# A change to a kernel

A Trainium2 kernel in raw Bass. Each change is traced through the code before it is run; then its result is given, and at the end why.

## The inputs

From the reference program:

~~~python
kernel_name = 'mk_recurrent_d1_jaxref_r8_4167d1'
~~~

The reference program's inputs, by name, type and shape:

~~~text
L0_attn_x: float32 [2, 1024, 128]
L0_attn_W_qkv: float32 [4, 128, 3072]
L0_attn_W_r: float32 [4, 128, 1024]
L0_attn_W_o: float32 [4, 1024, 128]
L0_attn_u: float32 [16, 64]
L0_attn_v: float32 [16, 64]
L0_attn_ln1_g: float32 [4, 128]
L0_attn_ln1_b: float32 [4, 128]
L0_attn_W_ff1: float32 [4, 128, 512]
L0_attn_b_ff1: float32 [4, 512]
L0_attn_W_ff2: float32 [4, 512, 128]
L0_attn_b_ff2: float32 [4, 128]
L0_attn_ln2_g: float32 [4, 128]
L0_attn_ln2_b: float32 [4, 128]
L0_ffn_w_router: float32 [8, 128]
L0_ffn_w_up: float32 [8, 512, 128]
L0_ffn_b_up: float32 [8, 512]
L0_ffn_w_down: float32 [8, 128, 512]
L0_ffn_b_down: float32 [8, 128]
~~~

## The kernel

This version passes the check below. Parts that the changes do not touch are left out, as marked.

~~~python
from contextlib import ExitStack
import concourse.bass as bass
from concourse import mybir
LAYERS, BATCH, SEQ, D, HEADS, DH, FF = 4, 2, 1024, 128, 16, 64, 512
EXPERTS, UP = 8, 512
PAIRS = HEADS // 2
# ... lines 7 to 16 stand in the diff
    f32r = mybir.dt.float32r
    ALU = mybir.AluOpType
    ACT = mybir.ActivationFunctionType
    AX = mybir.AxisListType.X
    SCALE = DH ** -0.5
    EPS = 1e-5
    ctx = ExitStack()
    with ctx:
        def sb(name, shape, dt=f32):
            return ctx.enter_context(nc.sbuf_tensor(name, shape, dt))
        def sem(name):
            return ctx.enter_context(nc.semaphore(name))
# ... lines 29 to 32 left out
        c_dram = nc.dram_tensor("c_scratch", [HEADS, 2, SEQ], f32).ap()
        rowsum_dram = nc.dram_tensor("rowsum_scratch", [PAIRS, 2, SEQ], f32).ap()
# ... lines 35 to 40 left out
        hT = sb("hT", [D, SEQ])
        h_hi = sb("h_hi", [D, SEQ], f32r)
        h_lo = sb("h_lo", [D, SEQ], f32r)
        big = sb("big", [128, 8 * SEQ])
# ... lines 45 to 50 left out
        q1 = sb("q1", [128, 2, 2, SEQ], f32r)
        q2 = sb("q2", [128, 2, 2, SEQ], f32r)
        k1 = sb("k1", [128, 2, 2, SEQ], f32r)
        k2 = sb("k2", [128, 2, 2, SEQ], f32r)
        qm = sb("qm", [128, 2, SEQ], f32r)
        kq_hi = sb("kq_hi", [128, 2, SEQ], f32r)
        kq_lo = sb("kq_lo", [128, 2, SEQ], f32r)
        v_slot = sb("v_slot", [128, 2, KT, 128])
# ... lines 59 to 65 stand in the diff
        rc_hi = sb("rc_hi", [128, 128], f32r)
        rc_lo = sb("rc_lo", [128, 128], f32r)
        rrow = sb("rrow", [2 * HEADS, SEQ], f32r)
# ... lines 69 to 71 left out
        rs_l = sb("rs_l", [128, 4])
# ... lines 73 to 80 stand in the diff
        lg = sb("lg", [128, 16, EXPERTS])
        w_rt = sb("w_rt", [D, EXPERTS])
        tie = sb("tie", [128, EXPERTS, EXPERTS])
        rt1 = sb("rt1", [128, 16, EXPERTS])
# ... lines 85 to 91 stand in the diff
        xT = flat_acc[:, 0:SEQ]
        yT = flat_probs[:, 0:SEQ].rearrange("p (t n) -> p t n", n=128)
        xn = big[:, 0:TOK]
        gacc = big[:, TOK:2 * TOK]
        gate_b = [big[:, TOK * (2 + i):TOK * (3 + i)] for i in range(2)]
# ... lines 97 to 104 left out
        bank = [ctx.enter_context(nc.psum_tensor(f"bank{i}", [128, HALF], f32)) for i in range(4)]
        mxp = ctx.enter_context(nc.psum_tensor("mxp", [128, 2, HALF], f32))
        pv = ctx.enter_context(nc.psum_tensor("pv", [128, HALF], f32))
        pj = ctx.enter_context(nc.psum_tensor("pj", [128, HALF], f32))
        acc_bank = [pv, pj]
        consts = sem("consts_loaded")
        ready0 = sem("constants_ready")
        seeded = sem("semaphores_seeded")
        x_in = sem("x_loaded")
        ln_t, ln_var, ln_rs, ln_y, ln_b, ln_out = (sem(s) for s in (
            "ln_transposed", "ln_variance", "ln_rstd", "ln_normalised", "ln_back", "ln_out"))
        dve_chain, act_chain = sem("dve_chain"), sem("act_chain")
        xn_out = sem("xn_stored")
        lg_done, route_ln, route_ex, route_g, route_tr, route_cp, route_out = (sem(s) for s in (
            "logits", "route_sub", "route_exp", "route_gates", "route_transposed", "route_copied", "route_stored"))
        e_in = [sem("expert_loaded0"), sem("expert_loaded1")]
# ... lines 121 to 135 stand in the diff
        add_done = [sem("sum_added0"), sem("sum_added1")]
        pv_ev, sum_mm, sum_cp, sum_out = sem("pv_evacuated"), sem("sum_mm"), sem("sum_copied"), sem("sums_stored")
        rc_in, rc_chain, rc_done, rrow_in = sem("sums_loaded"), sem("rc_chain"), sem("rc_done"), sem("rc_rows")
# ... lines 139 to 146 stand in the diff
        @block.sync
        def _(sp):
            for s, k in SEEDS:
                sp.sem_inc(s, k)
            sp.sem_inc(seeded, 1)
# ... lines 152 to 155 left out
            sp.dma_start(st_rT, a["rT"]).then_inc(consts, 16)
# ... lines 157 to 166 left out
            with sp.Fori(0, EXPERTS // 2) as ep:
                for s in range(2):
# ... lines 169 to 173 left out
                    sp.dma_start(gate_b[s], route_dram[bass.ds(e, 1), :].broadcast_to([128, TOK])).then_inc(e_in[s], 16)
# ... lines 175 to 179 left out
            def load_w(m, l, p):
                sp.wait_ge(w_split, m + 1)
                sp.wait_ge(seeded, 1)
                sp.dma_start(w_raw[:, 0:2, :], a["W_qkv"][l, :, 0:2 * SEQ].rearrange(
                    "d (t a n) -> d t a n", t=2, n=128)[:, :, p, :]).then_inc(wraw_in, 16)
# ... lines 185 to 266 stand in the diff
                    sp.dma_start(raw(rrow[0:HEADS, :]), raw(rc_hi[:, :])).then_inc(rrow_in, 16)
                    sp.dma_start(raw(rrow[HEADS:2 * HEADS, :]), raw(rc_lo[:, :])).then_inc(rrow_in, 16)
                sp.wait_ge(ln_out, 4 * b * LAYERS + 4 * LAYERS + 4)
                sp.dma_start(st_wv, a["xT"].rearrange("d (b n) -> d b n", b=BATCH)[:, b, :]).then_inc(fin_in, 16)
                sp.dma_start(st_wk, g_dram[b]).then_inc(fin_in, 16)
                sp.wait_ge(fin_done, 2 * b + 4)
                sp.dma_start(out_t.rearrange("d (b n) -> d b n", b=BATCH)[:, b, :], st_t0).then_inc(res_out, 16)
            sp.wait_ge(res_out, BATCH * 16 + 16)
        @block.tensor
        def _(pe):
            def ln(H, half):
                for i in range(4):
                    t = half * 4 + i
                    last = nc.tensor.transpose(mxp[:, half, i * 128:(i + 1) * 128], xT[:, t * 128:(t + 1) * 128], ident[:, :])
                last.then_inc(ln_t, 1)
            def ln_back(H, half):
                pe.wait_ge(ln_y, H + 1)
                for i in range(4):
                    last = nc.tensor.transpose(mxp[:, half, i * 128:(i + 1) * 128], yT[:, half * 4 + i, :], ident[:, :])
# ... lines 286 to 302 left out
            for t in range(16):
                last = nc.tensor.transpose(bank[t // 4][0:EXPERTS, (t % 4) * 128:(t % 4 + 1) * 128], lg[:, t, :], ident[:, :])
# ... lines 305 to 307 left out
            with pe.Fori(0, EXPERTS // 2) as ep:
                for s in range(2):
# ... lines 310 to 315 left out
                    def down(tc):
                        pe.wait_ge(mo_acc, e * 4 + tc + 7)
                        pe.wait_ge(gelu_done, (e * 4 + tc) * 4 + 8)
                        for f in range(4):
                            last = nc.tensor.matmul(acc_bank[tc % 2][:, :], e_dn[s][:, f, :], e_h[tc % 2][:, f, :],
                                                    start=(f == 0), stop=(f == 3))
                        last.then_inc(down_done, 1)
                    pe.wait_ge(e_in[s], ep * 64 + 64)
                    up(0)
                    for tc in range(4):
# ... lines 326 to 334 stand in the diff
                ops = [(w_hi, w, h_hi), (w_hi, w, h_lo), (w_lo, w, h_hi)]
                if kind == "k":
                    ops += [(w_hi, 2, r_hi), (w_hi, 2, r_lo), (w_lo, 2, r_hi)]
                for j, (wt, k, x) in enumerate(ops):
                    last = nc.tensor.matmul(pj[:, :], wt[:, k, :], x[:, cols], start=(j == 0), stop=(j == len(ops) - 1))
# ... lines 340 to 358 stand in the diff
                                 start=False, stop=True).then_inc(st_done, 1)
            def sums(n, half):
                for h in range(2):
# ... lines 362 to 424 stand in the diff
                            pe.wait_ge(v_ev, 16 * g + i - 3)
                        b_i = (i + 2) % 4
                        if i in (2, 3):
# ... lines 428 to 434 stand in the diff
                        max_tile(n0, 0, t)
                        t += 1
# ... lines 437 to 450 stand in the diff
                        if i < 2 * PAIRS:
                            if i >= 4:
                                pe.wait_ge(vec_norm, 2 * PAIRS * g + i - 3)
                            nc.tensor.matmul(bank[i % 4][:, :], sel[:, i // 2, :], rrow[:, (i % 2) * HALF:(i % 2 + 1) * HALF],
                                             start=True, stop=True).then_inc(bc_mm, 1)
                        if i >= 3:
                            o = i - 3
                            pe.wait_ge(vec_norm, 2 * PAIRS * g + o + 1)
                            last = nc.tensor.matmul(acc_bank[o % 2][:, :], w_o[:, o // 2, :],
                                                    vecT[:, o // 2, (o % 2) * HALF:(o % 2 + 1) * HALF],
# ... lines 461 to 467 left out
                    for half in range(2):
                        ln_back(H + half, half)
                        pe.wait_ge(ln_out, H + half + 1)
                        hs = slice(half * HALF, (half + 1) * HALF)
# ... lines 472 to 488 left out
        def _(act):
# ... lines 490 to 510 left out
            with act.Fori(0, EXPERTS // 2) as ep:
                for s in range(2):
                    e = ep * 2 + s
                    act.wait_ge(e_in[s], ep * 64 + 64)
                    for tc in range(4):
                        act.wait_ge(down_done, e * 4 + tc + 1)
                        for f in range(4):
                            act.wait_ge(up_done, (e * 4 + tc) * 4 + f + 1)
                            nc.scalar.activation(e_h[tc % 2][:, f, :], bank[f][:, :], ACT.Gelu,
                                                 bias=bias_e[:, s, f:f + 1]).then_inc(gelu_done, 1)
            act.wait_ge(mo_acc, 4 * EXPERTS + 8)
# ... lines 522 to 550 stand in the diff
                    act.wait_ge(sum_out, 32 * n + 1)
                nc.scalar.activation(srow[:, half * HALF:(half + 1) * HALF], pj[:, :], ACT.Copy).then_inc(sum_cp, 1)
            with act.Fori(0, BATCH) as b:
                with act.Fori(0, LAYERS) as l:
                    g = b * LAYERS + l
# ... lines 556 to 570 stand in the diff
                        if i >= 4 and c == 0:
                            act.wait_ge(v_out[t % 2], 64 * g + 16 * (t // 2))
                        nc.scalar.activation((st_t0, st_t1)[t % 2][:, c * HALF:(c + 1) * HALF], bank[(i + 2) % 4][:, :],
                                             ACT.Copy).then_inc(v_ev, 1)
# ... lines 575 to 585 stand in the diff
                        ln(H + half, half, None)
                    for half in range(2):
                        hs = slice(half * HALF, (half + 1) * HALF)
                        ln_finish(H + half, half, hT[:, hs], par[:, 0:1], par[:, 1:2])
                        for f in range(4):
                            act.wait_ge(f1_mm, 8 * g + 4 * half + f + 1)
                            nc.scalar.activation(hid[:, f, hs], bank[f][:, :], ACT.Relu, bias=par[:, 5 + f:6 + f])\
                                .then_inc(f1_act, 1)
                    for half in range(2):
                        hs = slice(half * HALF, (half + 1) * HALF)
# ... lines 596 to 599 left out
                    for half in range(2):
                        hs = slice(half * HALF, (half + 1) * HALF)
                        ln_finish(H + 2 + half, half, hT[:, hs], par[:, 2:3], par[:, 3:4])
        @block.vector
        def _(dve):
# ... lines 605 to 667 left out
            with dve.Fori(0, EXPERTS // 2) as ep:
                for s in range(2):
                    e = ep * 2 + s
                    dve.wait_ge(e_in[s], ep * 64 + 64)
                    for tc in range(4):
# ... lines 673 to 675 left out
                        nc.vector.scalar_tensor_tensor(e_tmp, acc_bank[tc % 2][:, :], bias_e[:, s, 4:5], gate_b[s][:, ts],
                                                       op0=ALU.add, op1=ALU.mult).then_inc(wc_chain, 1)
                        dve.wait_ge(wc_chain, e * 4 + tc + RC + 1)
                        nc.vector.tensor_tensor(gacc[:, ts], gacc[:, ts], e_tmp, ALU.add).then_inc(mo_acc, 1)
            dve.wait_ge(sig, 1)
            nc.vector.tensor_tensor(gacc, gacc, gate_b[0], ALU.mult).then_inc(gfin, 1)
            WC0 = RC + 4 * EXPERTS
            def lo_half(m, i):
                kq, c = i // 2, i % 2
                cs = slice(c * HALF, (c + 1) * HALF)
                dve.wait_ge(hi_done, 4 * m + i + 1)
# ... lines 687 to 715 stand in the diff
                        nc.vector.tensor_copy(ac, pr).then_inc(add_done[0], 1)
# ... lines 717 to 752 stand in the diff
                    nc.vector.tensor_copy(rc_hi[:, :], rc[:, :]).then_inc(rc_chain, 1)
                    dve.wait_ge(rc_chain, 2 * g + 2)
                    nc.vector.tensor_tensor(rc_lo[:, :], rc[:, :], rc_hi[:, :].bitcast(f32), ALU.subtract).then_inc(rc_done, 1)
                    dve.wait_ge(pv_ev, 2 * (n0 + PAIRS) + 1)
                    for i in range(2 * PAIRS):
                        v = vecT[:, i // 2, (i % 2) * HALF:(i % 2 + 1) * HALF]
                        dve.wait_ge(bc_mm, 2 * PAIRS * g + i + 1)
# ... lines 760 to 766 stand in the diff
                            ln(4 * g + 4 + 2 * k + half, half, None)
                dve.wait_ge(ln_out, 4 * b * LAYERS + 4 * LAYERS + 4)
                dve.wait_ge(fin_in, b * 32 + 32)
                nc.vector.tensor_tensor(st_t0, hT[:, :], st_wk, ALU.mult).then_inc(fin_done, 1)
                dve.wait_ge(fin_done, 2 * b + 3)
                nc.vector.tensor_tensor(st_t0, st_t0, st_wv, ALU.add).then_inc(fin_done, 1)
        @block.gpsimd
        def _(pool):
            pool.wait_ge(seeded, 1)
            pool.wait_ge(ready0, 3)
            def split_w(m):
                pool.wait_ge(wraw_in, 32 * m + 32)
                pool.wait_ge(proj, 4 * m + 1)
                nc.gpsimd.tensor_tensor(w_hi[:, :, :], w_raw[:, :, :], zeros[:, 0:384].rearrange("p (a n) -> p a n", a=3),
                                        ALU.add).then_inc(split_chain, 1)
# ... lines 782 to 792 stand in the diff
                        nc.gpsimd.tensor_tensor(ac, pr, zeros[:, :], ALU.add).then_inc(add_done[1], 1)
                    else:
                        pool.wait_ge(add_done[1], 16 * n + step + 2)
                        nc.gpsimd.tensor_tensor(ac, ac, pr, ALU.add).then_inc(add_done[1], 1)
                    if split2 and step == SPLIT_AT:
                        split_w(n + 2)
            with pool.Fori(0, BATCH) as b:
                with pool.Fori(0, LAYERS) as l:
# ... lines 801 to 811 stand in the diff
    ang = pos[:, None] * freq[None, :].astype(np.float32)
    return np.ascontiguousarray(np.concatenate([np.sin(ang), np.cos(ang)], axis=-1).T.astype(np.float32))
def kernel(**inputs):
# ... lines 815 to 820 left out
    sel = np.zeros((2 * HEADS, PAIRS, 128), np.float32)
# ... lines 822 to 851 left out
~~~

## The check

Each version is built for the chip and then run in the instruction-level simulator with its race detector on. The run must end, and the outputs must be finite and agree with the reference within bounds. A version can fail by a data race, a semaphore race, a deadlock, NaN or inf, wrong values, a read of memory that it has not written, or a refusal by the build. The simulator fills memory that was never written with NaN and refuses most reads of bytes that still belong to an earlier tile. The race detector takes semaphore waits and drains, with what follows from them, as order. Queue order serves between TensorE's matmuls and transposes, except in the row-tile case below; on another engine it does not order a compute instruction's write after an earlier compute instruction's read, whatever the distance. It also counts as data races, when nothing orders them, two engines on one PSUM bank and 32-partition quadrant, reads included; two matmuls from different row tiles of one tiling mode into one bank and quadrant; and two Pool instructions in which different Q7 cores both read or both write the same 16 partitions, the cores being counted from each operand's start partition. A wait on an engine's compute instruction covers its earlier compute instructions. Most reads of SBUF or PSUM bytes last written under another tensor's name are refused, padding included.

## Change 1, to the kernel above

~~~diff
--- before.py
+++ after.py
@@ -7,10 +7,13 @@
 KT = SEQ // 128
 HALF = 512
 TOK = BATCH * SEQ
-MX_TILES = 16
+MX_TILES = 32
 PROJ = [("k", 0), ("k", 1), ("q", 0), ("q", 1)]
-MX_AT = [0, 0, 0, 0, 0, 0, 1, 2, 1, 2, 1, 2, 1, 2, 2, 2]
-SPLIT_AT = 6
+PROJ_AT = {6: 0, 7: 1, 11: 2, 13: 3}
+MX_AT = [0, 0, 0, 2, 3, 2, 3, 2, 3, 2, 3, 2, 3, 2, 3, 2]
+SPLIT_AT = 3
+EXP0 = 64
+TAIL_AT = 1
 SUM_AT = 9
 def build(nc, a, out_t):
     f32 = mybir.dt.float32
@@ -59,7 +62,8 @@
         w_raw = sb("w_raw", [D, 3, 128])
         w_hi = sb("w_hi", [D, 3, 128], f32r)
         w_lo = sb("w_lo", [D, 3, 128], f32r)
-        mx = sb("mx", [128, 2, 2, 4])
+        mx = sb("mx", [128, 2, 2, 4, 2])
+        mx_all = sb("mx_all", [128, 2, 2, 4])
         m_hl = sb("m_hl", [128, 2, 2, 2, 4], f32r)
         srow = sb("srow", [128, SEQ])
         rc = sb("rc", [128, 128])
@@ -73,8 +77,7 @@
         rs_y = sb("rs_y", [128, 4])
         rs_t = sb("rs_t", [128, 3, 4])
         rstd = sb("rstd", [128, 4])
-        c_hi = sb("c_hi", [HEADS, SEQ], f32r)
-        c_lo = sb("c_lo", [HEADS, SEQ], f32r)
+        c_hl = sb("c_hl", [HEADS, 2, SEQ], f32r)
         wku = sb("wku", [D, HEADS])
         wrv = sb("wrv", [D, HEADS])
         bias_e = sb("bias_e", [128, 2, 5])
@@ -85,7 +88,7 @@
         rt2 = sb("rt2", [128, 16, EXPERTS])
         rt3 = sb("rt3", [128, 16])
         vecT = big[:, :].rearrange("p (a n) -> p a n", a=PAIRS)
-        st_wv, st_wk, st_wr, st_rT, st_u, st_v, st_t0, st_t1 = (big[:, SEQ * i:SEQ * (i + 1)] for i in range(8))
+        st_wv, st_rT, st_t0, st_t1, st_wk, st_wr, st_u, st_v = (big[:, SEQ * i:SEQ * (i + 1)] for i in range(8))
         hid = big[:, 0:4 * SEQ].rearrange("p (f n) -> p f n", f=4)
         flat_acc = acc[:, :, :, :].rearrange("p a b n -> p (a b n)")
         flat_probs = probs[:, :, :].rearrange("p a n -> p (a n)")
@@ -121,15 +124,15 @@
         up_done, gelu_done, down_done, mo_acc = (sem(s) for s in ("up_done", "gelu_done", "down_done", "expert_added"))
         sig, gfin, g_out = sem("sigmoid_done"), sem("gate_final"), sem("gate_stored")
         h_in = sem("h_loaded")
-        layer_in, weights_in = sem("stage_a_loaded"), sem("layer_weights_loaded")
+        cw_in, layer_in, weights_in = sem("c_weights_loaded"), sem("stage_a_loaded"), sem("layer_weights_loaded")
         hh_done, hl_done = sem("h_hi_done"), sem("h_lo_done")
         wc_done, wc_chain = sem("c_weights_done"), sem("c_weights_chain")
         c_mm, c_hi_done, c_lo_done, c_out = sem("c_mm"), sem("c_hi_done"), sem("c_lo_done"), sem("c_stored")
         v_mm, v_ev, v_out = sem("v_mm"), sem("v_evacuated"), [sem("v_stored0"), sem("v_stored1")]
         wraw_in, w_split, proj = sem("w_raw_loaded"), sem("w_split"), sem("projected")
         hi_done, lo_done = sem("proj_hi_done"), sem("proj_lo_done")
-        dup_k, dup_q, v_in = sem("k_tiles_written"), sem("q_tiles_written"), sem("v_slot_loaded")
-        m_chain, split_chain = sem("m_hi_done"), sem("w_hi_done")
+        max_tiles, score_tiles, v_in = sem("max_tiles_written"), sem("score_tiles_written"), [sem("v_slot_loaded0"), sem("v_slot_loaded1")]
+        m_chain, split_chain = sem("m_chain"), sem("w_hi_done")
         mx_mm, mx_red, m_split = sem("max_tile"), sem("max_reduced"), sem("max_split")
         m_row = [sem("m_rows0"), sem("m_rows1")]
         st_done, exp_done, pv_done = sem("scores"), sem("exps"), sem("pv_step")
@@ -139,8 +142,9 @@
         bc_mm, vec_norm, op_done, x1_done = sem("rc_broadcast"), sem("vec_normalised"), sem("out_projected"), sem("residual_done")
         f1_mm, f1_act, f2_mm, x2_done = sem("ff1_mm"), sem("ff1_act"), sem("ff2_mm"), sem("ff2_out")
         fin_in, fin_mul, fin_done, res_out = sem("final_loaded"), sem("final_mul"), sem("final_done"), sem("result_stored")
-        SEEDS = [(exp_done, 4), (pv_done, 2), (add_done[0], 2), (add_done[1], 2), (sum_cp, 1), (pv_ev, 1),
-                 (sum_mm, 3), (sum_out, 1), (dup_k, 1), (dup_q, 1), (mx_mm, 1), (mx_red, 1),
+        SEEDS = [(exp_done, EXP0 + 4), (pv_done, 2), (add_done[0], 2), (add_done[1], 2), (sum_cp, 1), (pv_ev, 1),
+                 (sum_mm, 3), (sum_out, 1), (max_tiles, 1), (score_tiles, 1), (mx_mm, 1), (mx_red, 2),
+                 (st_done, 1), (op_done, 1),
                  (proj, 1), (w_split, 1), (m_row[0], 1), (m_row[1], 1),
                  (mo_acc, 8), (gelu_done, 4), (down_done, 2), (fin_done, 2), (res_out, 16)]
         block = ctx.enter_context(nc.Block())
@@ -185,82 +189,97 @@
                 sp.dma_start(w_raw[:, 2, :], a["W_r"][l].rearrange("d (a n) -> d a n", n=128)[:, p, :]).then_inc(wraw_in, 16)
             def raw(x):
                 return x.bitcast(f32)
-            def k_tiles(m, p, s):
-                sp.wait_ge(lo_done, 4 * m + 2)
-                sp.wait_ge(sum_mm, 2 * m + 1)
+            def tiles(m, s, c_rows, v_free=None):
+                sp.wait_ge(lo_done, 4 * m + 4)
+                sp.wait_ge(mx_mm, 32 * m + 1)
                 for h in range(2):
-                    hi, lo = (raw(x[64 * h:64 * h + 64, 0, :]) for x in (kq_hi, kq_lo))
-                    sp.dma_start(raw(k1[0:64, s, h, :]), hi).then_inc(dup_k, 16)
-                    sp.dma_start(raw(k1[64:128, s, h, :]), lo).then_inc(dup_k, 16)
-                    sp.dma_start(raw(k2[0:64, s, h, :]), hi).then_inc(dup_k, 16)
-                    sp.dma_start(raw(k2[64:66, s, h, :]), c_dram[2 * p + h]).then_inc(dup_k, 16)
-            def q_tiles(m, s):
-                sp.wait_ge(lo_done, 4 * m + 4)
-                sp.wait_ge(mx_mm, 16 * m + 1)
+                    hs = slice(64 * h, 64 * h + 64)
+                    sp.dma_start(raw(k2[0:64, s, h, :]), raw(kq_hi[hs, 0, :])).then_inc(max_tiles, 16)
+                    sp.dma_start(raw(qm[0:64, h, :]), raw(kq_hi[hs, 1, :])).then_inc(max_tiles, 16)
+                    c_rows(h)
+                if v_free is not None:
+                    sp.wait_ge(pv_done, v_free)
                 for h in range(2):
-                    hi, lo = (raw(x[64 * h:64 * h + 64, 1, :]) for x in (kq_hi, kq_lo))
-                    sp.dma_start(raw(qm[0:64, h, :]), hi).then_inc(dup_q, 16)
-                    sp.dma_start(raw(q1[0:64, s, h, :]), hi).then_inc(dup_q, 16)
-                    sp.dma_start(raw(q1[64:128, s, h, :]), hi).then_inc(dup_q, 16)
-                    sp.dma_start(raw(q2[0:64, s, h, :]), lo).then_inc(dup_q, 16)
+                    hs = slice(64 * h, 64 * h + 64)
+                    sp.dma_start(raw(k1[0:64, s, h, :]), raw(kq_hi[hs, 0, :])).then_inc(score_tiles, 16)
+                    sp.dma_start(raw(k1[64:128, s, h, :]), raw(kq_lo[hs, 0, :])).then_inc(score_tiles, 16)
+                    sp.dma_start(raw(q1[0:64, s, h, :]), raw(kq_hi[hs, 1, :])).then_inc(score_tiles, 16)
+                    sp.dma_start(raw(q1[64:128, s, h, :]), raw(kq_hi[hs, 1, :])).then_inc(score_tiles, 16)
+                    sp.dma_start(raw(q2[0:64, s, h, :]), raw(kq_lo[hs, 1, :])).then_inc(score_tiles, 16)
             def load_v(g, m, p, s):
                 sp.dma_start(v_slot[:, s, :, :], v_dram.rearrange(
-                    "t k (a n) -> k t a n", n=128)[:, :, p, :]).then_inc(v_in, 16)
+                    "t k (a n) -> k t a n", n=128)[:, :, p, :]).then_inc(v_in[s], 16)
             def m_rows(m, s, half):
                 sp.wait_ge(m_split, 2 * m + half + 1)
                 for h in range(2):
                     for i in range(2):
                         sp.dma_start(raw(q2[66 + i:67 + i, s, h, half * HALF:(half + 1) * HALF]),
                                      raw(m_hl[:, half, h, i, :])).then_inc(m_row[half], 16)
-            def unit(g, l, p, s, prep, split2):
+            def store_sums(n, p):
+                sp.wait_ge(sum_cp, 2 * n + 3)
+                sp.wait_ge(seeded, 1)
+                for h in range(2):
+                    sp.dma_start(rowsum_dram.rearrange("a h n -> h a n")[h, p, :], srow[64 * h:64 * h + 1, :]).then_inc(sum_out, 16)
+            def unit(g, l, p, s, prev=True, proj2=True, nxt=True):
                 n = g * PAIRS + p
-                if split2:
+                if proj2:
                     load_w(n + 2, l, p + 2)
-                if prep:
-                    k_tiles(n + 1, p + 1, 1 - s)
-                    q_tiles(n + 1, 1 - s)
+                if nxt:
+                    sp.wait_ge(st_done, 32 * n + 1)
+                    tiles(n + 1, 1 - s, lambda h: sp.dma_start(
+                        raw(k2[64:66, 1 - s, h, :]), c_dram[2 * p + 2 + h]).then_inc(max_tiles, 16), 16 * n + 2)
                     load_v(g, n + 1, p + 1, 1 - s)
+                if prev:
+                    store_sums(n - 1, p - 1)
+                if nxt:
                     m_rows(n + 1, 1 - s, 0)
                     m_rows(n + 1, 1 - s, 1)
-                sp.wait_ge(sum_cp, 2 * n + 3)
-                for h in range(2):
-                    sp.dma_start(rowsum_dram.rearrange("a h n -> h a n")[h, p, :], srow[64 * h:64 * h + 1, :]).then_inc(sum_out, 16)
             with sp.Fori(0, BATCH) as b:
                 sp.wait_ge(res_out, 16 * b + 16)
                 sp.wait_ge(fin_done, 2 * b + 2)
                 sp.dma_start(hT[:, :], xn_dram[b]).then_inc(h_in, 16)
                 with sp.Fori(0, LAYERS) as l:
                     g = b * LAYERS + l
+                    load_w(g * PAIRS, l, 0)
+                    sp.wait_ge(op_done, 2 * g + 1)
+                    sp.dma_start(st_wk, a["W_qkv"][l, :, SEQ:2 * SEQ]).then_inc(cw_in, 16)
+                    sp.dma_start(st_u, a["u"].broadcast_to([128, SEQ])).then_inc(cw_in, 16)
+                    sp.dma_start(st_wr, a["W_r"][l]).then_inc(cw_in, 16)
+                    sp.dma_start(st_v, a["v"].broadcast_to([128, SEQ])).then_inc(cw_in, 16)
                     sp.wait_ge(ln_out, 4 * g + 4)
-                    load_w(g * PAIRS, l, 0)
-                    sp.dma_start(st_wk, a["W_qkv"][l, :, SEQ:2 * SEQ]).then_inc(layer_in, 16)
-                    sp.dma_start(st_wr, a["W_r"][l]).then_inc(layer_in, 16)
-                    sp.dma_start(st_u, a["u"].broadcast_to([128, SEQ])).then_inc(layer_in, 16)
-                    sp.dma_start(st_v, a["v"].broadcast_to([128, SEQ])).then_inc(layer_in, 16)
+                    sp.wait_ge(seeded, 1)
                     sp.dma_start(st_rT, a["rT"]).then_inc(layer_in, 16)
                     sp.dma_start(st_wv, a["W_qkv"][l, :, 2 * SEQ:3 * SEQ]).then_inc(layer_in, 16)
+                    load_w(g * PAIRS + 1, l, 1)
                     sp.dma_start(w_o[:, :, :], a["W_o"][l].rearrange("(a p) d -> p a d", p=128)).then_inc(weights_in, 16)
                     sp.dma_start(w_f1[:, :], a["W_ff1"][l]).then_inc(weights_in, 16)
                     sp.dma_start(w_f2[:, :, :], a["W_ff2"][l].rearrange("(c p) d -> p c d", p=128)).then_inc(weights_in, 16)
                     sp.dma_start(par[:, :], a["par"][l]).then_inc(weights_in, 16)
-                    load_w(g * PAIRS + 1, l, 1)
                     sp.wait_ge(c_lo_done, 2 * g + 2)
                     sp.wait_ge(c_hi_done, 2 * g + 2)
-                    sp.dma_start(c_dram[:, 0, :], raw(c_hi[:, :])).then_inc(c_out, 16)
-                    sp.dma_start(c_dram[:, 1, :], raw(c_lo[:, :])).then_inc(c_out, 16)
+                    def first_c(h):
+                        sp.dma_start(raw(k2[64:66, 0, h, :]), raw(c_hl[h:h + 1, :, :])).then_inc(max_tiles, 16)
+                    tiles(g * PAIRS, 0, first_c)
+                    sp.dma_start(c_dram[:, 0, :], raw(c_hl[:, 0, :])).then_inc(c_out, 16)
+                    sp.dma_start(c_dram[:, 1, :], raw(c_hl[:, 1, :])).then_inc(c_out, 16)
                     sp.wait_ge(c_out, 32 * g + 32)
-                    k_tiles(g * PAIRS, 0, 0)
-                    q_tiles(g * PAIRS, 0)
                     m_rows(g * PAIRS, 0, 0)
                     for i in range(2):
                         sp.wait_ge(v_out[i], 64 * g + 64)
                     load_v(g, g * PAIRS, 0, 0)
                     m_rows(g * PAIRS, 0, 1)
-                    with sp.Fori(0, PAIRS // 2 - 1) as j:
-                        unit(g, l, j * 2, 0, True, True)
-                        unit(g, l, j * 2 + 1, 1, True, True)
-                    unit(g, l, PAIRS - 2, 0, True, False)
-                    unit(g, l, PAIRS - 1, 1, False, False)
+                    with sp.Fori(0, 1) as p:
+                        unit(g, l, p, 0, prev=False)
+                    with sp.Fori(0, 2) as j:
+                        unit(g, l, j * 2 + 1, 1)
+                        unit(g, l, j * 2 + 2, 0)
+                    with sp.Fori(5, 6) as p:
+                        unit(g, l, p, 1)
+                    with sp.Fori(6, 7) as p:
+                        unit(g, l, p, 0, proj2=False)
+                    with sp.Fori(7, 8) as p:
+                        unit(g, l, p, 1, proj2=False, nxt=False)
+                    store_sums(g * PAIRS + 7, 7)
                     sp.wait_ge(sum_out, 32 * PAIRS * (g + 1) + 1)
                     sp.dma_start(rc[:, :], rowsum_dram.rearrange("a h (c n) -> (a h c) n", n=128)).then_inc(rc_in, 16)
                     sp.wait_ge(rc_done, g + 1)
@@ -326,9 +345,9 @@
                         if tc < 3:
                             up(tc + 1)
                         down(tc)
-            def project(m, i):
+            def project(m, i, after=(1, 2, 3)):
                 kind, c = PROJ[i]
-                if i:
+                if i in after:
                     pe.wait_ge(lo_done, 4 * m + i)
                 cols = slice(c * HALF, (c + 1) * HALF)
                 w = 1 if kind == "k" else 0
@@ -340,19 +359,18 @@
                 last.then_inc(proj, 1)
             def max_tile(m, s, t):
                 if t == 0:
-                    pe.wait_ge(dup_k, 128 * m + 129)
-                    pe.wait_ge(dup_q, 128 * m + 129)
-                half, h, j = t // 8, t // 4 % 2, t % 4
-                pe.wait_ge(mx_red, 16 * m + t + 1)
+                    pe.wait_ge(max_tiles, 96 * m + 97)
+                half, h, j, c = t // 16, t // 8 % 2, t // 2 % 4, t % 2
+                pe.wait_ge(mx_red, 32 * m + t + 1)
                 w = qm[0:66, h, half * HALF:(half + 1) * HALF].rearrange("p (q j) -> p j q", j=4)[:, j, :]
-                for c in range(2):
-                    last = nc.tensor.matmul(mxp[:, c, :], w, k2[0:66, s, h, c * HALF:(c + 1) * HALF], start=True, stop=True)
-                last.then_inc(mx_mm, 1)
+                nc.tensor.matmul(mxp[:, c, :], w, k2[0:66, s, h, c * HALF:(c + 1) * HALF],
+                                 start=True, stop=True).then_inc(mx_mm, 1)
             def scores(n, s, i):
                 half, kt, h = i // 16, i // 2 % 8, i % 2
                 if i % 16 == 0:
                     pe.wait_ge(m_row[half], 64 * n + 65)
-                pe.wait_ge(exp_done, 32 * n + i + 1)
+                    pe.wait_ge(score_tiles, 160 * n + 161)
+                pe.wait_ge(exp_done, EXP0 + 32 * n + i + 1)
                 ks, qs = slice(kt * 128, (kt + 1) * 128), slice(half * HALF, (half + 1) * HALF)
                 nc.tensor.matmul(bank[i % 4][:, :], k1[:, s, h, ks], q1[:, s, h, qs], start=True, stop=False)
                 nc.tensor.matmul(bank[i % 4][:, :], k2[0:68, s, h, ks], q2[0:68, s, h, qs],
@@ -362,63 +380,73 @@
                     pe.wait_ge(add_done[h], 16 * n + 8 * half + 10)
                     last = nc.tensor.matmul(pj[64 * h:64 * h + 64, :], ones[:, :], acc[:, half, h, :], start=True, stop=True)
                 last.then_inc(sum_mm, 1)
-            def unit(g, p, s, prep):
+            def unit(g, p, s, prev=True, proj2=True, nxt=True):
                 n = g * PAIRS + p
                 t = 0
                 for step in range(16):
                     half, kt = step // 8, step % 8
-                    if prep and step == 0:
-                        pe.wait_ge(w_split, n + 3)
-                        pe.wait_ge(sum_cp, 2 * n + 1)
-                    if prep and step < 4:
-                        project(n + 1, step)
-                    if prep and MX_AT[step] > 1:
+                    tiles = MX_AT[step] if nxt else 0
+                    if proj2 and step in PROJ_AT:
+                        i = PROJ_AT[step]
+                        if i == 0:
+                            pe.wait_ge(w_split, n + 4)
+                            pe.wait_ge(sum_cp, 2 * n + 1)
+                        if i == 2:
+                            pe.wait_ge(sum_cp, 2 * n + 2)
+                        project(n + 2, i, after=(1, 3))
+                    if tiles > 0:
                         max_tile(n + 1, 1 - s, t)
                         t += 1
                     if step < 15:
                         scores(n, s, 2 * step + 2)
                         scores(n, s, 2 * step + 3)
-                    elif prep:
+                    elif nxt:
                         scores(n + 1, 1 - s, 0)
                         scores(n + 1, 1 - s, 1)
-                    if prep and MX_AT[step] > 0:
+                    if tiles > 1:
                         max_tile(n + 1, 1 - s, t)
                         t += 1
                     if kt == 0:
                         pe.wait_ge(pv_ev, 2 * n + half + 1)
                     if step == 0:
-                        pe.wait_ge(v_in, 16 * n + 16)
+                        pe.wait_ge(v_in[s], 8 * n - 8 * s + 16)
                     for h in range(2):
                         i = 2 * step + h
-                        pe.wait_ge(exp_done, 32 * n + i + 5)
+                        pe.wait_ge(exp_done, EXP0 + 32 * n + i + 5)
                         last = nc.tensor.matmul(pv[64 * h:64 * h + 64, :], v_slot[:, s, kt, 64 * h:64 * h + 64],
                                                 probs[:, i % 4, :], start=(kt == 0), stop=(kt == 7))
                     last.then_inc(pv_done, 1)
+                    if tiles > 2:
+                        max_tile(n + 1, 1 - s, t)
+                        t += 1
+                    if prev and step == TAIL_AT:
+                        if nxt:
+                            pe.wait_ge(lo_done, 4 * n + 8)
+                        pe.wait_ge(sum_cp, 2 * n)
+                        sums(n - 1, 1)
                     if step == SUM_AT:
-                        if prep:
-                            pe.wait_ge(lo_done, 4 * n + 8)
+                        if proj2:
+                            pe.wait_ge(lo_done, 4 * n + 10)
                         pe.wait_ge(sum_cp, 2 * n + 1)
                         sums(n, 0)
-                pe.wait_ge(sum_cp, 2 * n + 2)
-                sums(n, 1)
             with pe.Fori(0, BATCH) as b:
                 with pe.Fori(0, LAYERS) as l:
                     g = b * LAYERS + l
                     n0 = g * PAIRS
                     pe.wait_ge(ln_out, 4 * g + 4)
-                    pe.wait_ge(hh_done, g + 1)
-                    pe.wait_ge(hl_done, g + 1)
                     pe.wait_ge(w_split, n0 + 2)
                     for i in range(4):
+                        if i < 2:
+                            pe.wait_ge(hh_done, 2 * g + i + 1)
+                            pe.wait_ge(hl_done, 2 * g + i + 1)
                         project(n0, i)
-                        if i == 1:
-                            pe.wait_ge(wc_done, g + 1)
-                            for half in range(2):
-                                hs = slice(half * HALF, (half + 1) * HALF)
-                                nc.tensor.matmul(bank[half][0:HEADS, :], wku[:, :], hT[:, hs], start=True, stop=False)
-                                nc.tensor.matmul(bank[half][0:HEADS, :], wrv[:, :], st_rT[:, hs], start=False, stop=True)\
-                                    .then_inc(c_mm, 1)
-                    pe.wait_ge(layer_in, 96 * g + 96)
+                    pe.wait_ge(layer_in, 32 * g + 32)
+                    pe.wait_ge(wc_done, g + 1)
+                    for half in range(2):
+                        hs = slice(half * HALF, (half + 1) * HALF)
+                        nc.tensor.matmul(bank[half][0:HEADS, :], wku[:, :], hT[:, hs], start=True, stop=False)
+                        nc.tensor.matmul(bank[half][0:HEADS, :], wrv[:, :], st_rT[:, hs], start=False, stop=True)\
+                            .then_inc(c_mm, 1)
                     t = 0
                     for i in range(16):
                         if i >= 4:
@@ -428,7 +456,15 @@
                             pe.wait_ge(c_lo_done, 2 * g + i - 1)
                         nc.tensor.matmul(bank[b_i][:, :], hT[:, (i // 2) * 128:(i // 2 + 1) * 128],
                                          st_wv[:, (i % 2) * HALF:(i % 2 + 1) * HALF], start=True, stop=True).then_inc(v_mm, 1)
-                        if i >= 6:
+                        if i >= 7:
+                            for _ in range(2):
+                                max_tile(n0, 0, t)
+                                t += 1
+                    pe.wait_ge(w_split, n0 + 3)
+                    for i in range(4):
+                        pe.wait_ge(lo_done, 4 * (n0 + 1) + i)
+                        project(n0 + 1, i, after=())
+                        if t < MX_TILES:
                             max_tile(n0, 0, t)
                             t += 1
                     while t < MX_TILES:
@@ -437,14 +473,22 @@
                     pe.wait_ge(v_ev, 16 * g + 16)
                     scores(n0, 0, 0)
                     scores(n0, 0, 1)
-                    with pe.Fori(0, PAIRS // 2 - 1) as j:
-                        unit(g, j * 2, 0, True)
-                        unit(g, j * 2 + 1, 1, True)
-                    unit(g, PAIRS - 2, 0, True)
-                    unit(g, PAIRS - 1, 1, False)
+                    with pe.Fori(0, 1) as p:
+                        unit(g, p, 0, prev=False)
+                    with pe.Fori(0, 2) as j:
+                        unit(g, j * 2 + 1, 1)
+                        unit(g, j * 2 + 2, 0)
+                    with pe.Fori(5, 6) as p:
+                        unit(g, p, 1)
+                    with pe.Fori(6, 7) as p:
+                        unit(g, p, 0, proj2=False)
+                    with pe.Fori(7, 8) as p:
+                        unit(g, p, 1, proj2=False, nxt=False)
+                    pe.wait_ge(sum_cp, 2 * (n0 + 7) + 2)
+                    sums(n0 + 7, 1)
                     pe.wait_ge(rrow_in, 32 * g + 32)
                     pe.wait_ge(weights_in, 64 * g + 64)
-                    pe.wait_ge(exp_done, 32 * (n0 + PAIRS) + 4)
+                    pe.wait_ge(exp_done, EXP0 + 32 * (n0 + PAIRS) + 4)
                     pe.wait_ge(sum_cp, 2 * (n0 + PAIRS) + 1)
                     pe.wait_ge(pv_ev, 2 * (n0 + PAIRS) + 1)
                     for i in range(2 * PAIRS + 3):
@@ -522,29 +566,33 @@
             nc.scalar.activation(gate_b[0], gacc, ACT.Sigmoid).then_inc(sig, 1)
             def hi_half(m, i):
                 kq, c = i // 2, i % 2
-                if i % 2 == 0:
-                    act.wait_ge((dup_k, dup_q)[kq], 128 * m + 1)
+                if i == 0:
+                    act.wait_ge(max_tiles, 96 * m + 1)
+                    act.wait_ge(score_tiles, 160 * m + 1)
                 act.wait_ge(proj, 4 * m + i + 2)
                 nc.scalar.activation(kq_hi[:, kq, c * HALF:(c + 1) * HALF], pj[:, :], ACT.Copy).then_inc(hi_done, 1)
-            def unit(g, p, s, prep):
+            def unit(g, p, prev=True, proj2=True):
                 n = g * PAIRS + p
                 for step in range(16):
-                    half, kt = step // 8, step % 8
                     act.wait_ge(pv_done, 16 * n + step + 1)
                     for h in range(2):
                         act.wait_ge(add_done[h], 16 * n + step + 1)
                         i = 2 * step + h
-                        act.wait_ge(st_done, 32 * n + i + 1)
+                        act.wait_ge(st_done, 32 * n + i + 2)
                         nc.scalar.activation(probs[:, i % 4, :], bank[i % 4][:, :], ACT.Exp, scale=SCALE).then_inc(exp_done, 1)
-                    if prep and step < 4:
-                        hi_half(n + 1, step)
-                    if step == SUM_AT:
+                    if prev and step == 0:
+                        evacuate(n - 1, p - 1, 1)
+                    if step == 8:
+                        evacuate(n, p, 0)
+                    if proj2 and step in PROJ_AT:
+                        hi_half(n + 2, PROJ_AT[step])
+                    if prev and step == TAIL_AT + 1:
+                        sum_copy(n - 1, 1)
+                    if step == SUM_AT + 1:
                         sum_copy(n, 0)
-                    if kt == 7:
-                        act.wait_ge(pv_done, 16 * n + step + 3)
-                        nc.scalar.activation(big[:, bass.ds(p * SEQ + half * HALF, HALF)],
-                                             pv[:, :], ACT.Copy).then_inc(pv_ev, 1)
-                sum_copy(n, 1)
+            def evacuate(n, p, half):
+                act.wait_ge(pv_done, 16 * n + 8 * half + 10)
+                nc.scalar.activation(big[:, bass.ds(p * SEQ + half * HALF, HALF)], pv[:, :], ACT.Copy).then_inc(pv_ev, 1)
             def sum_copy(n, half):
                 act.wait_ge(sum_mm, 2 * n + half + 4)
                 if half == 0:
@@ -556,15 +604,15 @@
                     n0 = g * PAIRS
                     act.wait_ge(h_in, b * 16 + 16)
                     act.wait_ge(ln_out, 4 * g + 4)
-                    nc.scalar.activation(h_hi[:, :], hT[:, :], ACT.Copy).then_inc(hh_done, 1)
-                    for i in range(2):
+                    for half in range(2):
+                        hs = slice(half * HALF, (half + 1) * HALF)
+                        nc.scalar.activation(h_hi[:, hs], hT[:, hs], ACT.Copy).then_inc(hh_done, 1)
+                    for i in range(4):
                         hi_half(n0, i)
                     for half in range(2):
                         act.wait_ge(c_mm, 2 * g + half + 1)
-                        nc.scalar.activation(c_hi[:, half * HALF:(half + 1) * HALF], bank[half][0:HEADS, :], ACT.Copy)\
+                        nc.scalar.activation(c_hl[:, 0, half * HALF:(half + 1) * HALF], bank[half][0:HEADS, :], ACT.Copy)\
                             .then_inc(c_hi_done, 1)
-                    for i in range(2, 4):
-                        hi_half(n0, i)
                     for i in range(16):
                         t, c = i // 2, i % 2
                         act.wait_ge(v_mm, 16 * g + i + 1)
@@ -575,11 +623,20 @@
                         if c:
                             act.wait_ge(v_ev, 16 * g + i + 1)
                             act.dma_start(v_dram[t], (st_t0, st_t1)[t % 2]).then_inc(v_out[t % 2], 16)
-                    with act.Fori(0, PAIRS // 2 - 1) as j:
-                        unit(g, j * 2, 0, True)
-                        unit(g, j * 2 + 1, 1, True)
-                    unit(g, PAIRS - 2, 0, True)
-                    unit(g, PAIRS - 1, 1, False)
+                    for i in range(4):
+                        hi_half(n0 + 1, i)
+                    with act.Fori(0, 1) as p:
+                        unit(g, p, prev=False)
+                    with act.Fori(0, 4) as j:
+                        unit(g, j + 1)
+                    with act.Fori(5, 6) as p:
+                        unit(g, p)
+                    with act.Fori(6, 7) as p:
+                        unit(g, p, proj2=False)
+                    with act.Fori(7, 8) as p:
+                        unit(g, p, proj2=False)
+                    evacuate(n0 + 7, 7, 1)
+                    sum_copy(n0 + 7, 1)
                     H = 4 * g + 4
                     act.wait_ge(weights_in, 64 * g + 64)
                     for half in range(2):
@@ -687,29 +744,30 @@
                 nc.vector.tensor_tensor(kq_lo[:, kq, cs], pj[:, :], kq_hi[:, kq, cs].bitcast(f32), ALU.subtract)\
                     .then_inc(lo_done, 1)
             def max_reduce(m, t):
-                half, h, j = t // 8, t // 4 % 2, t % 4
-                dve.wait_ge(mx_mm, 16 * m + t + 2)
-                nc.vector.reduce_max(mx[:, half, h, j:j + 1], mxp[:, :, :].rearrange("p c n -> p (c n)"), AX).then_inc(mx_red, 1)
-                if t % 8 == 7:
-                    dve.wait_ge(mx_red, 16 * m + t + 2)
+                half, h, j, c = t // 16, t // 8 % 2, t // 2 % 4, t % 2
+                dve.wait_ge(mx_mm, 32 * m + t + 2)
+                nc.vector.reduce_max(mx[:, half, h, j, c:c + 1], mxp[:, c, :], AX).then_inc(mx_red, 1)
+                if t % 16 == 15:
+                    dve.wait_ge(mx_red, 32 * m + t + 3)
+                    nc.vector.tensor_tensor(mx_all[:, half, :, :], mx[:, half, :, :, 0], mx[:, half, :, :, 1],
+                                            ALU.max).then_inc(m_chain, 1)
+                    dve.wait_ge(m_chain, 4 * m + 2 * half + 1)
                     dve.wait_ge(m_row[half], 64 * m + 1)
-                    nc.vector.tensor_scalar(m_hl[:, half, :, 0, :], mx[:, half, :, :], -1.0, None, ALU.mult).then_inc(m_chain, 1)
-                    dve.wait_ge(m_chain, 2 * m + half + 1)
-                    nc.vector.scalar_tensor_tensor(m_hl[:, half, :, 1, :], mx[:, half, :, :], -1.0,
+                    nc.vector.tensor_scalar(m_hl[:, half, :, 0, :], mx_all[:, half, :, :], -1.0, None, ALU.mult).then_inc(m_chain, 1)
+                    dve.wait_ge(m_chain, 4 * m + 2 * half + 2)
+                    nc.vector.scalar_tensor_tensor(m_hl[:, half, :, 1, :], mx_all[:, half, :, :], -1.0,
                                                    m_hl[:, half, :, 0, :].bitcast(f32), op0=ALU.mult,
                                                    op1=ALU.subtract).then_inc(m_split, 1)
-            def unit(g, p, s, prep):
+            def unit(g, p, proj2=True, nxt=True):
                 n = g * PAIRS + p
                 t = 0
                 for step in range(16):
                     half, kt = step // 8, step % 8
-                    if prep and MX_AT[step] > 1:
+                    tiles = MX_AT[step] if nxt else 0
+                    for _ in range(min(tiles, 2)):
                         max_reduce(n + 1, t)
                         t += 1
-                    if prep and MX_AT[step] > 0:
-                        max_reduce(n + 1, t)
-                        t += 1
-                    dve.wait_ge(exp_done, 32 * n + 2 * step + 5)
+                    dve.wait_ge(exp_done, EXP0 + 32 * n + 2 * step + 5)
                     pr, ac = probs[:, 2 * step % 4, :], acc[:, half, 0, :]
                     if kt == 0:
                         dve.wait_ge(sum_mm, 2 * n + half + 2)
@@ -717,36 +775,47 @@
                     else:
                         dve.wait_ge(add_done[0], 16 * n + step + 2)
                         nc.vector.tensor_tensor(ac, ac, pr, ALU.add).then_inc(add_done[0], 1)
-                    if prep and step < 4:
-                        lo_half(n + 1, step)
+                    if proj2 and step in PROJ_AT:
+                        lo_half(n + 2, PROJ_AT[step])
+                    if tiles > 2:
+                        max_reduce(n + 1, t)
+                        t += 1
             with dve.Fori(0, BATCH) as b:
                 with dve.Fori(0, LAYERS) as l:
                     g = b * LAYERS + l
                     n0 = g * PAIRS
-                    dve.wait_ge(hh_done, g + 1)
-                    nc.vector.tensor_tensor(h_lo[:, :], hT[:, :], h_hi[:, :].bitcast(f32), ALU.subtract).then_inc(hl_done, 1)
-                    dve.wait_ge(layer_in, 96 * g + 96)
+                    for half in range(2):
+                        hs = slice(half * HALF, (half + 1) * HALF)
+                        dve.wait_ge(hh_done, 2 * g + half + 1)
+                        nc.vector.tensor_tensor(h_lo[:, hs], hT[:, hs], h_hi[:, hs].bitcast(f32), ALU.subtract).then_inc(hl_done, 1)
+                    lo_half(n0, 0)
+                    dve.wait_ge(cw_in, 64 * g + 64)
                     for i, (w, uv, o) in enumerate(((st_wk, st_u, wku), (st_wr, st_v, wrv))):
-                        nc.vector.tensor_tensor((st_t0, st_t1)[i], w, uv, ALU.mult).then_inc(wc_chain, 1)
+                        nc.vector.tensor_tensor(w, w, uv, ALU.mult).then_inc(wc_chain, 1)
+                        lo_half(n0, i + 1)
                         dve.wait_ge(wc_chain, WC0 + 2 * g + i + 1)
-                        last = nc.vector.tensor_reduce(o[:, :], (st_t0, st_t1)[i].rearrange("p (h d) -> p h d", d=DH), AX, ALU.add)
+                        last = nc.vector.tensor_reduce(o[:, :], w.rearrange("p (h d) -> p h d", d=DH), AX, ALU.add)
                     last.then_inc(wc_done, 1)
-                    for i in range(2):
-                        lo_half(n0, i)
+                    lo_half(n0, 3)
                     for half in range(2):
                         dve.wait_ge(c_hi_done, 2 * g + half + 1)
                         hs = slice(half * HALF, (half + 1) * HALF)
-                        nc.vector.tensor_tensor(c_lo[:, hs], bank[half][0:HEADS, :], c_hi[:, hs].bitcast(f32), ALU.subtract)\
+                        nc.vector.tensor_tensor(c_hl[:, 1, hs], bank[half][0:HEADS, :], c_hl[:, 0, hs].bitcast(f32), ALU.subtract)\
                             .then_inc(c_lo_done, 1)
-                    for i in range(2, 4):
-                        lo_half(n0, i)
-                    for t in range(MX_TILES):
+                    for t in range(18):
                         max_reduce(n0, t)
-                    with dve.Fori(0, PAIRS // 2 - 1) as j:
-                        unit(g, j * 2, 0, True)
-                        unit(g, j * 2 + 1, 1, True)
-                    unit(g, PAIRS - 2, 0, True)
-                    unit(g, PAIRS - 1, 1, False)
+                    for i in range(4):
+                        lo_half(n0 + 1, i)
+                        max_reduce(n0, 18 + i)
+                    for t in range(22, MX_TILES):
+                        max_reduce(n0, t)
+                    with dve.Fori(0, 3) as j:
+                        unit(g, j * 2)
+                        unit(g, j * 2 + 1)
+                    with dve.Fori(6, 7) as p:
+                        unit(g, p, proj2=False)
+                    with dve.Fori(7, 8) as p:
+                        unit(g, p, proj2=False, nxt=False)
                     dve.wait_ge(rc_in, 16 * g + 16)
                     nc.vector.reciprocal(rc[:, :], rc[:, :]).then_inc(rc_chain, 1)
                     dve.wait_ge(rc_chain, 2 * g + 1)
@@ -760,7 +829,7 @@
                         nc.vector.tensor_tensor(v, bank[i % 4][:, :], v, ALU.mult).then_inc(vec_norm, 1)
                     for half in range(2):
                         hs = slice(half * HALF, (half + 1) * HALF)
-                        dve.wait_ge(op_done, 2 * g + half + 1)
+                        dve.wait_ge(op_done, 2 * g + half + 2)
                         nc.vector.tensor_tensor(xT[:, hs], acc_bank[half][:, :], hT[:, hs], ALU.add).then_inc(x1_done, 1)
                     for k in range(2):
                         for half in range(2):
@@ -782,11 +851,11 @@
                 pool.wait_ge(split_chain, m + 1)
                 nc.gpsimd.tensor_tensor(w_lo[:, :, :], w_raw[:, :, :], w_hi[:, :, :].bitcast(f32), ALU.subtract)\
                     .then_inc(w_split, 1)
-            def unit(g, p, s, split2):
+            def unit(g, p, split2):
                 n = g * PAIRS + p
                 for step in range(16):
                     half, kt = step // 8, step % 8
-                    pool.wait_ge(exp_done, 32 * n + 2 * step + 6)
+                    pool.wait_ge(exp_done, EXP0 + 32 * n + 2 * step + 6)
                     pr, ac = probs[:, (2 * step + 1) % 4, :], acc[:, half, 1, :]
                     if kt == 0:
                         pool.wait_ge(sum_mm, 2 * n + half + 2)
@@ -801,11 +870,13 @@
                     g = b * LAYERS + l
                     split_w(g * PAIRS)
                     split_w(g * PAIRS + 1)
-                    with pool.Fori(0, PAIRS // 2 - 1) as j:
-                        unit(g, j * 2, 0, True)
-                        unit(g, j * 2 + 1, 1, True)
-                    unit(g, PAIRS - 2, 0, False)
-                    unit(g, PAIRS - 1, 1, False)
+                    with pool.Fori(0, 3) as j:
+                        unit(g, j * 2, True)
+                        unit(g, j * 2 + 1, True)
+                    with pool.Fori(6, 7) as p:
+                        unit(g, p, False)
+                    with pool.Fori(7, 8) as p:
+                        unit(g, p, False)
 def position_encoding(np):
     pos = np.arange(SEQ - 1, -1, -1, dtype=np.float32)
     freq = np.float32(1.0) / np.power(np.float32(10000.0), np.arange(0, D, 2, dtype=np.float32) / np.float32(D))
~~~

### Trace

1. Hunks in order.
- Constants: MX_TILES 32, PROJ_AT, MX_AT, SPLIT_AT 3, EXP0 64, TAIL_AT.
- SBUF: mx gains an axis, mx_all is new, c_hi and c_lo become c_hl; the st_* views of big are permuted.
- Semaphores: cw_in, max_tiles, score_tiles, v_in per slot; new seeds for st_done and op_done, mx_red 2.
- SP: tiles, store_sums, unit, prologue, loops.
- PE: project(after), one-bank max_tile, scores, unit, prologue, tail.
- ACT: hi_half, evacuate, sum_copy placement, half-wise h_hi, prologue.
- DVE: max_reduce with mx_all, unit, prologue, op_done +1.
- Pool: unit and loops.

2. MX_AT sum: steps 3..15 give seven 2s and six 3s, 14+18=32, equal to MX_TILES. In the prologue, PE does 9*2=18 tiles for i=7..15, 4 among the projections, then 10. DVE does range(18), 18..21, 22..31. The orders match.

3. Do the two mxp banks collide? PE tile t waits `mx_red, 32*m+t+1`; with seed 2 that means reductions 0..t-2 are done, so bank t%2 is free. DVE waits `mx_mm 32*m+t+2`, seed 1, so tile t is written. DVE reads only `mxp[:, c, :]`, the other bank. At t=0 of the next m, tile 30 is reduced and bank 0 is free. At t%16==15, 32m+t+3 is seed 2 plus t+1 reductions, so the RAW into mx_all is ordered.

4. mx_all: is its rewrite ordered after the m_split read on the same DVE? Queue order would not serve. For m+1, t=15 falls in step 9 and t=31 in step 15 of unit m. DVE has by then waited on exp 16 (step 8) and exp 28 (step 14). Those exps follow scores, which wait m_row[half], whose DMAs follow m_split. Ordered. m_chain goes 4 per m; waits 4m+2half+1 and +2 agree.

5. Tile counters. max_tiles: three DMAs for each of two heads, 96 per unit; PE waits 96m+97 with seed 1. score_tiles: five times two, 160; scores wait 160n+161. ACT waits 96m+1 and 160m+1 before rewriting kq_hi, so both DMA sets have landed; DVE's kq_lo write follows through hi_done. v_in[s]: n=0 gives 16, n=1,s=1 gives 16, n=2 gives 32, n=7,s=1 gives 64, the fourth load. Correct.

6. Are slot 1-s buffers free? In unit n SP waits `st_done, 32*n+1`: seed 1 plus all scores through n-1. That frees k1, k2, q1, q2 of that slot. qm is freed by `mx_mm, 32*m+1` with m=n+1. v_slot is freed by pv_done 16n+2, seed 2 plus 16n. The prologue's slot 0 was last read in unit 6, which the previous layer's sum_out and rc_done waits on SP already cover.

7. first_c moves c_hl[h] (one partition, 2×1024) to k2 rows 64 and 65: hi then lo, as c_dram[2p+h] gives. The element counts match, in the same style as rc_hi to rrow. SP waits c_lo_done and c_hi_done first. Other heads read c_dram only after c_out 32g+32.

8. Permuted big. Slots: 0 wv, 1 rT, 2 t0, 3 t1, 4 wk, 5 wr, 6 u, 7 v. SP loads slots 4..7 before ln_out while hid uses 0..3. Do vecT readers still use 4..7? `op_done, 2*g+1`, seed 1, means both out-projection halves of layer g-1 are done; at g=1 that is 3. Covered. At g=0 these slots held gate_b, and slots 2,3 held gacc under a store. The g_out wait stands in left-out lines; the printed old loop DMAs into slots 0..5 without such a wait and passes, so the wait likely precedes this loop. ACT's first st_t0 write follows h_in, issued after it. For b=1, fin_done 2b+2=4 and res_out 32 precede the loads, so slots 0, 2 and 4 used by the final sum are free.

9. Slots 2,3 now feed v_dram and are later evacuated for p=2,3. v_out 64g+64 on SP precedes load_v, v_in, pv and ACT's evacuations. Slot 1's rT is read by c_mm, earlier on PE. Slots 4,5 are multiplied in place in fp32 `tensor_tensor`, which the Trainium skill's VectorE page says has no two-port mode, so exact in-place is harmless; the reduce waits wc_chain.

10. Prologue pj. PE project 0..3 needs lo_done 4m+i. DVE runs lo 0, product, lo 1, reduce, product, lo 2, reduce, lo 3. ACT runs hi 0..3 before c_hi, and c_mm now follows all projections. No cycle. Project 0 needs half 0 of h_hi and h_lo; project 1 needs half 1. Then V tile i=2 waits c_lo_done 2g+1 for bank 0, i=3 waits 2g+2 for bank 1.

11. project(n0+2,0) in unit 0 has no lo_done wait (after=(1,3)) and prev is False. Can it overwrite pj while DVE reads it for lo_half(n0+1,3)? DVE issues that lo before reduction 21; PE's max_tile t=23 waited for reduction 21, and a wait on an engine's compute instruction covers earlier compute instructions of that engine. Closed. In units 1..5 the tail sums wait lo_done 4n+8.

12. Middle trip, unit n, pj: step 1 sums(n-1,1), copied by ACT at step 2; step 6 projection waits sum_cp 2n+1 (seed 1 plus 2n). Projection 1 waits lo_done 4(n+2)+1. Step 9 sums(n,0) waits lo_done 4n+10, both halves of k. Step 11 waits sum_cp 2n+2, met by ACT's copy at step 10. Step 13 waits lo_done +3. ACT's exps 20,21 need nothing from PE later than its step 9 scores, so no cycle. Unit 6 reaches step 9 after the tail's lo wait; unit 7 follows it.

13. pv: evacuate(n-1,1) at ACT step 0 waits 16n+2, all pv steps so far; PE step 0 pv waits pv_ev 2n+1 after issuing scores 2,3. ACT exps 0,1 need scores issued in step 15 of n-1. No cycle. Step 8 is the same with 16n+10 and 2n+2.

14. Three-tile step 6: DVE reduces A,B, waits exp 12, adds, does lo 0, reduces C. PE does project 0, A, scores, B, pv, C; step 7 waits lo 0, then A, scores 16,17, and B waits C's reduction. ACT's hi 0 comes after exps 12,13 and waits tiles(n+1), which SP issues at the unit's start. Progresses.

15. Sums: acc half 1 of unit n waits sum_mm 2n+3, sums(n-1,1) done at step 1. srow half 0 at step 10 waits sum_out 32n+1; SP stores n-1 once sum_cp is 2n+1 (step 2) and before m_rows(n+1,0), so no cycle. The final store is 7, total 32*8*(g+1)+1.

16. Weights: SP loads 0,1 then n+2 for p=0..5; Pool splits the same. PE waits w_split n+4, seed 1 plus n+3 splits. The split waits proj 4m+1, earlier projections done. Exp seeds 68 match EXP0 in all printed waits. Loops: PE and SP run 0;1,2;3,4;5;6;7 with slots 0,1,0,1,0,1,0,1; ACT runs 0;1..4;5;6;7.

17. Weighing: no fault stands. The riskiest new access is the early load into slots 4..7 during the feed-forward, closed by `sp.wait_ge(op_done, 2 * g + 1)`; next is pj in unit 0, closed through mx_red. Residual risk lies in left-out lines and semaphore-race rules over the seeds. The forecast is a pass.

Verdict before the run: it passes the check (chance of passing: 80 in 100).

### Result

The version passed the check.

## Why change 1 passed

A near version failed with a semaphore race:

~~~text
SemaphoreRace: SP (I-357) increments semaphore 152:v_slot_loaded from 16 to 32 and is not ordered after PE (I-1511)'s wait for it >= 16, which can be met by SP (I-293) (incremented it to 16) and also by this update: on hardware the wait may pass after either.
~~~

From that version to this one (the hunks that bear on the fault; 4 others are left out):

~~~diff
--- before.py
+++ after.py
@@ -132,5 +132,5 @@
         wraw_in, w_split, proj = sem("w_raw_loaded"), sem("w_split"), sem("projected")
         hi_done, lo_done = sem("proj_hi_done"), sem("proj_lo_done")
-        max_tiles, score_tiles, v_in = sem("max_tiles_written"), sem("score_tiles_written"), sem("v_slot_loaded")
+        max_tiles, score_tiles, v_in = sem("max_tiles_written"), sem("score_tiles_written"), [sem("v_slot_loaded0"), sem("v_slot_loaded1")]
         m_chain, split_chain = sem("m_chain"), sem("w_hi_done")
         mx_mm, mx_red, m_split = sem("max_tile"), sem("max_reduced"), sem("max_split")
@@ -198,4 +198,6 @@
                     sp.dma_start(raw(qm[0:64, h, :]), raw(kq_hi[hs, 1, :])).then_inc(max_tiles, 16)
                     c_rows(h)
+                if v_free is not None:
+                    sp.wait_ge(pv_done, v_free)
                 for h in range(2):
                     hs = slice(64 * h, 64 * h + 64)
@@ -207,5 +209,5 @@
             def load_v(g, m, p, s):
                 sp.dma_start(v_slot[:, s, :, :], v_dram.rearrange(
-                    "t k (a n) -> k t a n", n=128)[:, :, p, :]).then_inc(v_in, 16)
+                    "t k (a n) -> k t a n", n=128)[:, :, p, :]).then_inc(v_in[s], 16)
             def m_rows(m, s, half):
                 sp.wait_ge(m_split, 2 * m + half + 1)
@@ -225,6 +228,5 @@
                     sp.wait_ge(st_done, 32 * n + 1)
                     tiles(n + 1, 1 - s, lambda h: sp.dma_start(
-                        raw(k2[64:66, 1 - s, h, :]), c_dram[2 * p + 2 + h]).then_inc(max_tiles, 16))
-                    sp.wait_ge(pv_done, 16 * n + 2)
+                        raw(k2[64:66, 1 - s, h, :]), c_dram[2 * p + 2 + h]).then_inc(max_tiles, 16), 16 * n + 2)
                     load_v(g, n + 1, p + 1, 1 - s)
                 if prev:
@@ -408,5 +410,5 @@
                         pe.wait_ge(pv_ev, 2 * n + half + 1)
                     if step == 0:
-                        pe.wait_ge(v_in, 16 * n + 16)
+                        pe.wait_ge(v_in[s], 8 * n - 8 * s + 16)
                     for h in range(2):
                         i = 2 * step + h
~~~

The fragile place is V loading. SP may issue unit n+1's `load_v` once `pv_done` reaches `16 * n + 2`. With the seed of 2, that covers only the steps before unit n. In unit 0 the seed alone meets it. The other waits ahead of that load (`w_split`, `seeded`, `lo_done`, `mx_mm`, `st_done`) are met by prologue work or seeds. So the second V load can be issued before PE reaches its first V wait.

In the near version both loads incremented one `v_in`, and PE waited for `16 * n + 16`. The message names the wait for at least 16, and the SP updates to 16 and to 32. These are likely the slot 0 load and the slot 1 load. The deciding rule is the message's: a later increment must be ordered after a wait that it could also meet, or after the increments which that wait counted. The Trainium skill's DMA page gives the chip hazard: two DMAs in flight on one semaphore can fill the count before the first has landed.

Here `.then_inc(v_in[s], 16)` and `pe.wait_ge(v_in[s], 8 * n - 8 * s + 16)` separate the slots. Within a layer, a slot's next load waits for `pv_done` of `16 * (n + 1) + 2`. That needs all of unit n's steps, which follow PE's wait.

The kernel before the change shared `v_in` safely. Its load followed `lo_done` of unit n+1, whose last projection PE issued at step 3, after the V wait at step 0.

The trace in hindsight. The forecast was right. Step 6 held the deciding fact: "v_slot is freed by pv_done 16n+2". Read one unit later, it also orders a slot's next increment after PE's wait. Step 5 recounted only the `v_in` values and never asked which increments could meet a wait, so the reason for two semaphores was not stated, and step 17 ranked other places first.

Step 10 is false in "PE project 0..3 needs lo_done 4m+i": the default `after=(1, 2, 3)` gives that wait to 1, 2 and 3 only, and project 0 has none.

Step 8 rested on left-out lines for `g_out` and argued from the old loop. The pass settles, for the simulator, the doubts about early loads at g=0 and about the seeds.

To carry over. When a change moves work earlier so that a DMA for the next slot can be issued before the consumer's current wait, check which increments can meet that wait, not only whether its value is right. If that wait is to count one slot's load alone and not the total of both, a semaphore shared by both slots then needs an ordering wait or one semaphore per slot.
